# A change to a kernel

A Trainium2 kernel in raw Bass. Each change is traced through the code before it is run; then its result is given, and at the end why.

## The inputs

From the reference program:

~~~python
kernel_name = 'mk_macaron_d1_jaxref_r8_b0f5b7'
~~~

The reference program's inputs, by name, type and shape:

~~~text
L0_attn_x: float32 [16, 256, 128]
L0_attn_W_attn: float32 [128, 384]
L0_attn_b_attn: float32 [384]
L0_attn_W_proj: float32 [128, 128]
L0_attn_b_proj: float32 [128]
L0_ffn_Wg: float32 [16, 128]
L0_ffn_bg: float32 [16]
L0_ffn_Wgu: float32 [16, 128, 256]
L0_ffn_bgu: float32 [16, 256]
L0_ffn_Wd: float32 [16, 128, 128]
L0_ffn_bd: float32 [16, 128]
~~~

## The kernel

This version passes the check below. Parts that the changes do not touch are left out, as marked.

~~~python
from contextlib import ExitStack
import numpy as np
import concourse.bass as bass
from concourse import mybir
F32 = mybir.dt.float32
F32R = mybir.dt.float32r
BF16 = mybir.dt.bfloat16
I32 = mybir.dt.int32
U32 = mybir.dt.uint32
ALU = mybir.AluOpType
ACT = mybir.ActivationFunctionType
AX = mybir.AxisListType
P = 128
B, T, C = 16, 256, 128
N = B * T
NT = N // P
QUAD = 4
# ... lines 18 to 20 left out
E, TOPK, F = 16, 2, 128
ROW = C + 1
# ... lines 23 to 29 left out
EW = 2 * F + C
NEG = -1e30
H, D = 16, 8
SCALE = D ** -0.5
GRP = 4
# ... lines 35 to 41 stand in the diff
K_ID, K_TRI = 0, 128
K_E, K_BASE, K_ROW, K_ROW128, K_BASEP = 256, 272, 288, 289, 290
K_U = 291
K_MQ, K_MK = 323, 451
K_SEL = 579
K_EW = K_SEL + GRP * P
K_NUM = K_EW + E
K_NONE = K_NUM + NT * TOPK
K_W = K_NONE + TILES
def shape_constants():
# ... lines 52 to 63 left out
    e = np.arange(E)
    k[:E, K_U:K_U + E] = e[:, None] <= e[None, :]
    k[:E, K_U + E:K_U + 2 * E] = e[:, None] < e[None, :]
# ... lines 67 to 74 stand in the diff
        self.eng, self.sem, self.count, self.turns = eng, sem, 0, 0
    def mark(self, ins):
        ins.then_inc(self.sem, 1)
        self.count += 1
        return self.count + self.turns
    def wait(self, value=None):
        self.eng.wait_ge(self.sem, self.count + self.turns if value is None else value)
# ... lines 82 to 88 left out
def build_block(nc, x, w_g, b_g, w_gu, w_d, b_gu, b_d, b_attn, b_proj, w_attn, w_proj, konst, out):
    ctx = ExitStack()
    with ctx:
        def sb(name, shape, dt=F32):
            return ctx.enter_context(nc.sbuf_tensor(name, shape, dt))
        def sem(name):
            return ctx.enter_context(nc.semaphore(name))
        banks = ctx.enter_context(nc.psum_tensor("banks", [P, 8, 512], F32))
        bank = [banks[:, i, :] for i in range(8)]
# ... lines 98 to 102 left out
        kc = sb("konst_sb", [P, K_W])
        ident = kc[:, K_ID:K_ID + P]
        tri = sb("tri", [P, P], BF16)
        ones = sb("ones", [P, P], BF16)
# ... lines 107 to 109 left out
        w_all = sb("w_experts", [P, E * EW])
        zeros = sb("zeros", [P, ROW])
        NB = E + 1
        bias_in = sb("bias_in", [NB, EW])
        bias_hi = sb("bias_hi", [NB, EW], BF16)
# ... lines 115 to 122 stand in the diff
        rstd = sb("rstd", [P, NT])
        neghalf = sb("neghalf", [P, NT])
        xnT = sb("xnT", [P, 2, QUAD * P])
        lg = sb("lg", [P, NQ, QUAD, E])
        mx = sb("mx", [P, NT, 8])
# ... lines 128 to 162 left out
        ysb_rows = sb("ysb", [P, QUAD * TOPK * ROW])
        ysb = ysb_rows[:, 0:UNROLL * C].rearrange("p (k i c) -> p k i c", k=DUOS, i=2)
        w_in = sb("w_attn_sb", [P, 3 * C])
        w_out = sb("w_proj_sb", [P, C])
        bqk = sb("bqk", [P, 2])
# ... lines 168 to 174 stand in the diff
        a_rs = sb("a_rs", [P, QUAD])
        xa = xnT[:, 0, :].rearrange("p (n c) -> p n c", n=QUAD)
        xaT = xnT[:, 1, :]
        parts = [sb(f"{n}_parts", [P, 3, QUAD * P], BF16) for n in "qk"]
# ... lines 179 to 191 stand in the diff
        a_yg = yg_rows.rearrange("p n c -> p (n c)")[:, 0:QUAD * TOPK * C].rearrange("p (n c) -> p n c", c=C)
        row_bufs = [buf.rearrange("p (n k) c -> p n k c", k=TOPK) for buf in (xt, yg_rows, spare_rows.rearrange("p (n c) -> p n c", c=ROW))]
# ... lines 194 to 205 left out
        def router_step(s, unit_of_first):
            q, odd = divmod(s - unit_of_first, 2)
# ... lines 208 to 214 stand in the diff
        s_bias3 = sem("s_bias3")
        s_setup = sem("s_setup")
# ... lines 217 to 256 left out
        s_asetup = sem("s_asetup")
# ... lines 258 to 275 left out
        a_vs = sem("a_vs")
        a_s = sem("a_s")
        a_s_low = sem("a_s_low")
        a_st_low = sem("a_st_low")
        a_max = sem("a_max")
        a_mTp = sem("a_mTp")
        a_mT = sem("a_mT")
        a_st = sem("a_st")
# ... lines 284 to 290 stand in the diff
        a_stack = [sem(f"a_stack{i}") for i in range(2)]
        x_t = x.rearrange("(n p) c -> p n c", p=P)
# ... lines 293 to 296 left out
        def stack_all(sp):
            def stack_pair(turn, half):
# ... lines 299 to 301 left out
                for which in range(2):
                    sp.wait_ge(a_low[which], x + 1)
                    if which == 0 and not first:
                        sp.wait_ge(a_st, scored)
                    src, dst = parts[which], stack_dram[which][half]
                    if which == 0:
                        for a in range(2):
                            sp.dma_start(dst[:, 3 * a:3 * a + 3, :], src[:, a:a + 1, :].to_broadcast([P, 3, QUAD * P])).then_inc(a_spread[0], 16)
                        sp.dma_start(dst[:, 6:8, :], src[:, 2:3, :].to_broadcast([P, 2, QUAD * P])).then_inc(a_spread[0], 16)
# ... lines 311 to 314 left out
                for which in range(2):
                    sp.wait_ge(a_spread[which], x * 48 + 48)
                    sp.dma_start(stack[which][:, half, :, :], stack_dram[which][half].rearrange("(m r) p t -> (r p) m t", m=H // 2)).then_inc(a_stack[half], 16)
# ... lines 318 to 327 left out
        def _(sp):
            sp.dma_start(xr[:, 0:QUAD, :], x_t[:, 0:QUAD, :]).then_inc(s_x[0], 16)
            sp.dma_start(kc[:, :], konst).then_inc(s_const, 16)
# ... lines 331 to 350 left out
            for f in range(2):
# ... lines 352 to 377 left out
                with sp.Fori(1, TURNS) as t:
                    for k in range(DUOS):
                        sp.wait_ge(s_goes, t * DUOS + (k + 1 - DUOS) + f * PAIRS)
                        sp.wait_ge(s_xTp, t * DUOS + (k + 1 - DUOS) + f * PAIRS)
                        if k % 2 == 0:
                            rows = rows_of_tiles(t, 2 * k)
# ... lines 384 to 394 left out
        def _(pool):
# ... lines 396 to 398 left out
            for f in range(2):
                if f == 1:
# ... lines 401 to 405 left out
                    def parts_of_pair(x):
                        for which in range(2):
# ... lines 408 to 411 left out
                            nc.gpsimd.tensor_tensor(parts[which][:, 2, :], rest[which][:, :], parts[which][:, 1, :],
                                                    ALU.subtract).then_inc(a_low[which], 1)
# ... lines 414 to 451 left out
                        scatter(q)
                if f == 0:
# ... lines 454 to 460 stand in the diff
                        pool.wait_ge(s_ysb[k], t)
                        for i in range(2):
# ... lines 463 to 467 left out
        def attention_scalar(act, router):
            def evac_xT(x):
                act.wait_ge(a_Tp, x + 1)
                nc.scalar.activation(xaT[:, :], bank[7][:, :], ACT.Identity).then_inc(a_xT, 1)
            def high(which, x):
                act.wait_ge(a_made[which], x + 1)
                beyond_first(act, a_spread[which], x * 48)
# ... lines 475 to 487 stand in the diff
                nc.scalar.activation(pT[:, s % 2, :],
# ... lines 489 to 496 stand in the diff
            high(1, 0)
            evac_v(0, 0)
            evac_xT(1)
            evac_max(0, 0)
            def unit(t, s):
                t, s = t + s // UNITS, s % UNITS
# ... lines 503 to 508 stand in the diff
                if steps.k is not None:
                    high(1, steps.k)
                if steps.v is not None:
                    evac_v(steps.v, steps.half)
                if steps.x is not None:
                    evac_xT(steps.x)
                if steps.sums is not None:
                    evac_sums(steps.sums)
# ... lines 517 to 522 stand in the diff
            nc.scalar.activation(bias3.rearrange("p (a c) -> p a c", c=C), zeros[:, 0:C].unsqueeze(1).to_broadcast([P, NB * EW // C, C]),
                                 ACT.Identity).then_inc(s_bzero, 1)
            for f in range(2):
                def copy_rows(q):
                    act.wait_ge(s_xn, f * NQ + q + 1)
                    nc.scalar.activation(rows_of(f, q)[:, :, 1, 0:C], rows_of(f, q)[:, :, 0, 0:C], ACT.Identity).then_inc(s_copy, 1)
                def evac_xn(q):
# ... lines 530 to 534 left out
                    nc.scalar.activation(xnT_of(f, q), bank[7] if merged(f, q) else bank[q % 2], ACT.Identity).then_inc(s_xnT, 1)
# ... lines 536 to 548 left out
                nc.scalar.activation(wts[:, 1, :], gap[:, :], ACT.Sigmoid, scale=-1.0).then_inc(s_wts, 1)
# ... lines 550 to 558 left out
                def copy_weights(t, k):
# ... lines 560 to 564 left out
                    for i in range(2):
                        last = nc.scalar.activation(w_tile[:, 2 * k + i, :], w_all[:, bass.ds(experts[key][k % 2 * 2 + i], EW)], ACT.Identity)
# ... lines 567 to 581 left out
        def attention_vector(dve, ch, router):
            def row(x, i):
                return xr[:, bass.ds(x * QUAD + i, 1), :].rearrange("p a c -> p (a c)")
            def combine(x):
                dve.wait_ge(a_got, (x + 1) * 16)
                for k in range(TOPK):
                    for i in range(QUAD):
                        last = nc.vector.scalar_tensor_tensor(out=row(x, i), in0=a_yg[:, TOPK * i + k, :], scalar=wts[:, k, bass.ds(x * QUAD + i, 1)],
# ... lines 590 to 592 left out
                    if k < TOPK - 1:
                        ch.wait()
                last.then_inc(a_comb, 1)
            def settle():
                ch.wait()
                ch.mark(nc.vector.memset(spare[:, :], 0.0))
            def stats(x):
# ... lines 600 to 606 left out
                ch.wait()
                nc.vector.tensor_scalar(a_ve[:, :], a_mv[:, :, 1], EPS, None, ALU.add).then_inc(a_veps, 1)
            def normalise(x):
                dve.wait_ge(a_rstd, x + 1)
                beyond_first(dve, a_Tp, x)
                for i in range(QUAD):
                    last = nc.vector.tensor_scalar(xa[:, i, :], row(x, i), a_mv[:, i, 0:1], a_rs[:, i:i + 1], ALU.subtract, ALU.mult)
                last.then_inc(a_xn, 1)
            def split_rest(which, x):
                dve.wait_ge(a_high[which], x + 1)
                beyond_first(dve, a_low[which], x)
                nc.vector.scalar_tensor_tensor(out=rest[which][:, :], in0=bank[7][:, :], scalar=bqk[:, which:which + 1],
                                               in1=parts[which][:, 0, :], op0=ALU.add, op1=ALU.subtract).then_inc(a_rest[which], 1)
            def row_max(t, s):
                n = t * UNITS + s
# ... lines 622 to 647 stand in the diff
                nc.vector.tensor_tensor(rows, bank[7][:, 0:QT * C], rows, ALU.add).then_inc(a_x2, 1)
            for x in range(2):
# ... lines 650 to 652 left out
                if x == 0:
                    for which in range(2):
# ... lines 655 to 657 left out
                        ch.wait()
                        nc.vector.tensor_tensor(parts[which][:, 2, :], rest[which][:, :], parts[which][:, 1, :],
                                                ALU.subtract).then_inc(a_low[which], 1)
            row_max(0, 0)
            row_max(0, 1)
            def unit(t, s):
# ... lines 664 to 666 left out
                if steps.scores_next:
                    row_max(*after(t, s, 2))
                if steps.q is not None:
                    split_rest(0, steps.q)
# ... lines 671 to 688 stand in the diff
            ch = Chain(dve, s_vec)
            def setup():
                dve.wait_ge(s_const, 48)
                nc.vector.tensor_copy(tri[:, :], kc[:, K_TRI:K_TRI + P]).then_inc(s_setup, 1)
                ch.mark(nc.vector.memset(ones[:, :], 1.0))
                nc.vector.memset(spread[:, :], -1.0 / C).then_inc(s_setup, 1)
                nc.vector.memset(share[:, :], 1.0 / C).then_inc(s_setup, 1)
                ch.mark(nc.vector.tensor_copy(utri[:, :], kc[0:E, K_U:K_U + 2 * E]))
                ch.mark(nc.vector.memset(macc[:, :, :], 0.0))
                nc.vector.tensor_copy(identb[:, :], ident).then_inc(s_asetup, 1)
                nc.vector.tensor_copy(mask_q[:, :], kc[:, K_MQ:K_MQ + P]).then_inc(s_asetup, 1)
                nc.vector.tensor_copy(mask_k[:, :], kc[:, K_MK:K_MK + P]).then_inc(s_asetup, 1)
# ... lines 701 to 707 stand in the diff
                        dve.wait_ge(s_x[q], 16)
                    else:
# ... lines 710 to 712 left out
                    ch.wait()
                    for t in range(QUAD * q, QUAD * q + QUAD):
                        ch.mark(nc.vector.bn_aggr(mv[:, t, :], st6[:, t, :]))
                def variances(q0, q1):
                    ch.wait()
                    ts = slice(QUAD * q0, QUAD * q1)
                    nc.vector.tensor_scalar(veps[:, ts], mv[:, ts, 1], EPS, None, ALU.add).then_inc(s_veps, 1)
                def normalise(q):
# ... lines 721 to 725 left out
                    for t in range(QUAD * q, QUAD * q + QUAD):
                        last = nc.vector.tensor_scalar(rows_of(f, q)[:, t - QUAD * q, 0, 0:C], xr[:, t, :], mv[:, t, 0:1], rstd[:, t:t + 1],
                                                       ALU.subtract, ALU.mult)
                    last.then_inc(s_xn, 1)
                reads = {}
                def read(q, what, ins):
                    if merged(f, q):
                        ins.then_inc(s_read, 1)
# ... lines 734 to 736 left out
                def after_read(q, what):
                    if merged(f, q):
                        dve.wait_ge(s_read, reads[what, q])
                    else:
                        ch.wait()
# ... lines 742 to 883 left out
                def gate(t, k):
# ... lines 885 to 890 left out
                    ch.wait()
                    nc.vector.scalar_tensor_tensor(out=gT[:, k, :], in0=ups, scalar=1.0, in1=gated, op0=ALU.add, op1=ALU.mult).then_inc(s_gated, 1)
                def targets(t, k):
                    for i in range(2):
                        dve.wait_ge(s_xt[2 * k + i], (t + 1 + f * TURNS) * 16)
                    nc.vector.tensor_tensor(going[:, 2 * k:2 * k + 2], xt[:, 2 * k:2 * k + 2, C],
                                            kc[:, bass.ds(t * UNROLL + (K_NONE + 2 * k), 2)], ALU.min).then_inc(s_goes, 1)
                def evac_y(t, k):
# ... lines 899 to 902 left out
                    ch.wait()
# ... lines 904 to 908 left out
                for q in range(NQ):
                    dve.wait_ge(s_got[q], 16)
                    for k in range(TOPK):
                        for t in range(q * QUAD, (q + 1) * QUAD):
                            ins = nc.vector.scalar_tensor_tensor(out=xr[:, t, :], in0=last_results[:, t, k * C:(k + 1) * C],
# ... lines 914 to 916 left out
                        if k < TOPK - 1:
                            ch.wait()
                    ins.then_inc(s_comb, 1)
        def attention_tensor(pe, router):
            pe.wait_ge(s_watt, 64)
            pe.wait_ge(s_asetup, 5)
            def rows_T(x):
                pe.wait_ge(a_xn, x + 1)
                for i in range(QUAD):
                    last = nc.tensor.transpose(bank[7][:, i * P:(i + 1) * P], xa[:, i, :], ident)
                last.then_inc(a_Tp, 1)
            def project(which, x):
                if which == 0:
# ... lines 930 to 939 stand in the diff
            def head(s, g):
                v, j = s // GRP, slot_of(s, g)
                r = j % 2 * HALF
                return slice(r, r + HALF), v // 2, 2 * g + j // 2, v % 2 * T
            def scores(t, s):
# ... lines 945 to 1015 stand in the diff
                if j == 0:
# ... lines 1017 to 1038 stand in the diff
            pe.wait_ge(a_rest[0], 1)
            project(1, 0)
            pe.wait_ge(a_rest[1], 1)
            values(0)
            pe.wait_ge(a_vs, 1)
# ... lines 1044 to 1047 left out
            max_T(0, 0)
            def bank7_read(t, s):
                steps = Steps(t, s)
# ... lines 1051 to 1056 stand in the diff
                return isinstance(t, int) and t == TURNS_A - 1
            def bank7_free(t, s):
                if last_turn(t) and router_step(s, 2) is not None:
                    pe.wait_ge(s_xnT, NQ + router_step(s, 2) + 1)
                elif last_turn(t) and (router_step(s, 3) is not None or router_step(s, 5) is not None):
                    pe.wait_ge(s_read, read_until(s))
                else:
                    bank7_read(t, s)
            def unit(t, s):
                t0, s0 = t, s
# ... lines 1067 to 1069 left out
                if steps.scores_next:
                    scores(*after(t, s, 2))
                if steps.max_next:
                    if s0 > 0:
                        bank7_free(*after(t0, s0 - 1, 0))
# ... lines 1075 to 1085 stand in the diff
                    project(1, steps.k)
                if steps.v is not None:
# ... lines 1088 to 1093 stand in the diff
                    weigh_values(*after(t0, s0 - 1, 0))
                if last_turn(t) and any(router_step(s, first) is not None for first in (2, 3, 5)):
                    bank7_read(t, s)
                    router(s)
# ... lines 1098 to 1103 stand in the diff
            pe.wait_ge(s_const, 48)
            for f in range(2):
                def transposes(q):
# ... lines 1107 to 1109 left out
                    to = bank[7] if merged(f, q) else bank[q % 2]
                    for i in range(QUAD):
                        last = nc.tensor.transpose(to[:, i * P:(i + 1) * P], rows_of(f, q)[:, i, 0, 0:C], ident)
                    last.then_inc(s_xnTp, 1)
                def logits(q):
# ... lines 1115 to 1117 left out
                    for i in range(QUAD):
                        last = nc.tensor.matmul(logits_bank(f, q)[:, i * E:(i + 1) * E], xnT_of(f, q)[:, i * P:(i + 1) * P], wg[:, :],
                                                start=True, stop=True)
                    last.then_inc(s_logit, 1)
                def ranks(q):
# ... lines 1123 to 1133 left out
                    nc.tensor.matmul(o.rearrange("p (n e) -> p n e", n=QUAD), ones[:, :],
                                     macc[:, q, :].unsqueeze(1).to_broadcast([P, QUAD, E]), start=False, stop=True).then_inc(s_rank, 1)
# ... lines 1136 to 1144 left out
                def column_sums(n):
# ... lines 1146 to 1150 left out
                    for i in range(2):
                        o, at = bank[6 + n % 2][:, i * 2 * F:(i + 1) * 2 * F], (2 * n + i) * EW
                        nc.tensor.matmul(o, share[0:3, :], bias3[0:3, at:at + 2 * F], start=True, stop=False)
                        last = nc.tensor.matmul(o, spread[:, :], w_all[:, at:at + 2 * F], start=False, stop=True)
# ... lines 1155 to 1178 left out
                def turn_x(t, k):
                    for i in range(2):
                        pe.wait_ge(s_xt[2 * k + i], (t + 1 + f * TURNS) * 16)
                    for i in range(2):
                        last = nc.tensor.transpose(bank[k % 2][:, i * P:(i + 1) * P], xt[:, 2 * k + i, 0:C], ident)
# ... lines 1184 to 1189 left out
                def gate_up(t, k):
# ... lines 1191 to 1194 left out
                    for i in range(2):
                        for which in range(2):
                            for h in range(2):
                                at = which * 2 * P + i * P
                                last = nc.tensor.matmul(bank[2 + k % 2][h * HALF:(h + 1) * HALF, at:at + P],
                                                        w_tile[:, 2 * k + i, which * F + h * HALF:which * F + (h + 1) * HALF],
                                                        xT[:, k % 2, i * P:(i + 1) * P], start=True, stop=True)
                    last.then_inc(s_gu, 1)
                def down(t, k):
                    n = t * DUOS + k + f * PAIRS
                    pe.wait_ge(s_gated, n + 1)
                    for i in range(2):
                        for h in range(2):
                            last = nc.tensor.matmul(bank[6 + k % 2][h * HALF:(h + 1) * HALF, i * C:(i + 1) * C],
                                                    gT[:, k, i * P + h * HALF:i * P + (h + 1) * HALF],
                                                    w_tile[:, 2 * k + i, 2 * F:EW], start=False, stop=i == 1)
                    last.then_inc(s_y, 1)
                expert_pipeline(pe, (1, turn_x), (4, down_bias), (2, gate_up), (4, down))
class Steps:
    def __init__(self, t, s):
        v, j = s // GRP, s % GRP
        b = t * SLOTS + v
        last = isinstance(t, int) and t == TURNS_A - 1
        half = v // 2
        self.half = 1 - half
        def pair(ahead):
# ... lines 1221 to 1225 left out
        self.divide = self.add = self.combine = self.normalise = None
        if v % 2 == 0:
# ... lines 1228 to 1231 left out
            if j == 3:
                self.combine = pair(2)
        else:
            if j == 0:
                self.v, self.normalise = pair(1), pair(2)
            if j == 1:
# ... lines 1238 to 1244 stand in the diff
def after(t, s, ahead):
    return t + (s + ahead) // UNITS, (s + ahead) % UNITS
def attention_loop(eng, unit, chain):
# ... lines 1248 to 1252 left out
            unit(t, s)
    if chain:
# ... lines 1255 to 1261 stand in the diff
    return nc.values_load_multi_w_load_instructions(table, engines=[eng.engine], min_val=0, max_val=most,
                                                    skip_runtime_bounds_check_because="the table is made on the chip")[1]
def beyond_first(eng, sem, value):
    if not isinstance(value, int) or value > 0:
        eng.wait_ge(sem, value)
def expert_pipeline(eng, *steps, chain=None):
    def slot(t, k, from_turn, to_turn):
        for behind, step in steps:
            pair = k - behind
# ... lines 1271 to 1288 left out
def kernel(**inputs):
# ... lines 1290 to 1292 left out
    parts = {
# ... lines 1294 to 1296 left out
        "w_gu": w["L0_ffn_Wgu"].reshape(E, C, F, 2).transpose(1, 0, 3, 2).reshape(C, E * 2 * F),
        "w_d": w["L0_ffn_Wd"].transpose(1, 0, 2).reshape(F, E * C),
        "b_gu": w["L0_ffn_bgu"].reshape(E, F, 2).transpose(0, 2, 1).reshape(E, 2 * F),
        "b_d": w["L0_ffn_bd"],
# ... lines 1301 to 1307 stand in the diff
    arrays, aps = {}, {}
    for name, a in parts.items():
# ... lines 1310 to 1315 left out
~~~

## The check

Each version is built for the chip and then run in the instruction-level simulator with its race detector on. The run must end, and the outputs must be finite and agree with the reference within bounds. A version can fail by a data race, a semaphore race, a deadlock, NaN or inf, wrong values, a read of memory that it has not written, or a refusal by the build. The simulator fills memory that was never written with NaN and refuses most reads of bytes that still belong to an earlier tile.

## Change 1, to the kernel above

~~~diff
--- before.py
+++ after.py
@@ -35,7 +35,9 @@
 QT = T // P
 HALF = P // 2
 PARTS = HALF // D
-ROWS_V = HALF + D
+QUARTER = P // 4
+MAXP = 2
+MAXROWS = HALF + MAXP * GRP
 SLOTS = 4
 UNITS = SLOTS * GRP
 TURNS_A = B // SLOTS
@@ -67,8 +69,9 @@
     k[:, K_MQ:K_MQ + P] = np.where(p[None, :] > p[:, None], NEG, 0)
     k[:, K_MK:K_MK + P] = np.where(p[:, None] > p[None, :], NEG, 0)
     for g in range(GRP):
-        for part in range(3):
-            k[part * GRP + g, K_SEL + g * P:K_SEL + (g + 1) * P] = 1
+        for part in range(MAXP):
+            for half in range(2):
+                k[half * HALF + part * GRP + g, K_SEL + g * P:K_SEL + (g + 1) * P] = 1
     return k
 class Chain:
     def __init__(self, eng, sem):
@@ -115,8 +118,11 @@
         bias_mid = sb("bias_mid", [NB, EW], BF16)
         bias_lo = sb("bias_lo", [NB, EW], BF16)
         bias3 = sb("bias3", [P, NB * EW], BF16)
-        vz = sb("values_spread", [P, SLOTS * QT * GRP, GRP * ROWS_V])
-        rows = vz.rearrange("p a w -> p (a w)")[:, 0:NT * TOPK * ROW].rearrange("p (n k c) -> p n k c", n=NT, k=TOPK)
+        by_token = sb("by_token", [P, NT * TOPK * ROW])
+        rows = by_token.rearrange("p (n k c) -> p n k c", n=NT, k=TOPK)
+        VW = 6 * 2 * D
+        vz = by_token[:, 0:SLOTS * QT * GRP * VW].rearrange("p (a w) -> p a w", w=VW)
+        vz_pairs = vz.rearrange("p a (j t w) -> p (a j) t w", t=3, w=2 * D)
         st6 = sb("st6", [P, NT, 6])
         mv = sb("mv", [P, NT, 2])
         veps = sb("veps", [P, NT])
@@ -168,7 +174,7 @@
         identb = sb("identb", [P, P], BF16)
         mask_q = sb("mask_q", [P, P], BF16)
         mask_k = sb("mask_k", [P, P], BF16)
-        select = sb("select", [3 * GRP, GRP, P], BF16)
+        select = sb("select", [MAXROWS, GRP, P], BF16)
         a_st6 = sb("a_st6", [P, QUAD, 6])
         a_mv = sb("a_mv", [P, QUAD, 2])
         a_ve = sb("a_ve", [P, QUAD])
@@ -179,13 +185,13 @@
         rest = [buf.rearrange("p a n f -> p (a n f)") for buf in (sig, upc)]
         stack = [sb(f"{n}_stack", [P, SLOTS // 2, H // 2, QUAD * P], BF16) for n in "qk"]
         mraw = sb("mraw", [P, QT, GRP])
-        mrest = sb("mrest", [P, QT, GRP])
-        mparts = sb("mparts", [P, QT, 3, GRP], BF16)
-        mT = sb("mT", [3 * GRP, 2, QT * P], BF16)
+        mparts = sb("mparts", [P, QT, MAXP, GRP], BF16)
+        mT = sb("mT", [MAXROWS, 2, QT * P], BF16)
         pT = sb("pT", [P, 2, 3 * GRP * P])
         w_tile = pT.rearrange("p a w -> p (a w)").rearrange("p (u w) -> p u w", u=UNROLL)
         ysum = sb("ysum", [P, QT * 2 * P])
-        rsum = sb("rsum", [P, QT * 2 * P])
+        rsum = sb("rsum", [P, QT * H])
+        yn = sb("yn", [P, QT * C])
         yT = sb("yT", [P, QT * P])
         spare = sb("spare", [P, 1])
         yg_rows = sb("yg", [P, QUAD * TOPK, ROW])
@@ -208,7 +214,7 @@
             return q if not odd and 0 <= q < MERGED else None
         def read_until(s):
             return sum(2 * q + first <= s for q in range(MERGED) for first in (3, 5))
-        last_results = vz.rearrange("p a w -> p (a w)")[:, 0:NT * TOPK * C].rearrange("p (n c) -> p n c", n=NT)
+        last_results = by_token[:, 0:NT * TOPK * C].rearrange("p (n c) -> p n c", n=NT)
         s_const = sem("s_const")
         s_wexp = sem("s_wexp")
         s_x = [sem(f"s_x{i}") for i in range(NQ)]
@@ -284,7 +290,11 @@
         a_exp = sem("a_exp")
         a_pv = sem("a_pv")
         a_ysum = sem("a_ysum")
-        a_y = sem("a_y")
+        a_read = sem("a_read")
+        a_ytok = sem("a_ytok")
+        a_yn = sem("a_yn")
+        a_ych = sem("a_ych")
+        a_yT = sem("a_yT")
         s_vz = sem("s_vz")
         a_proj = sem("a_proj")
         a_x2 = sem("a_x2")
@@ -454,7 +464,7 @@
                     pool.wait_ge(s_scat, 16 * NT * TOPK)
                     nc.gpsimd.memset(vz[:, :, :], 0.0).then_inc(s_pool, 1)
                     pool.wait_ge(s_pool, 3)
-                    nc.gpsimd.memset(vz[:, :, :].rearrange("p a (j w) -> p a j w", j=GRP)[:, :, :, P // 4:P // 4 + D], 1.0).then_inc(s_vz, 1)
+                    nc.gpsimd.memset(vz_pairs[:, :, 0:3:2, D:2 * D], 1.0).then_inc(s_vz, 1)
                 with pool.Fori(f * TURNS + 1, (f + 1) * TURNS + 1) as t:
                     for k in range(DUOS):
                         pool.wait_ge(s_pool, 2)
@@ -475,13 +485,13 @@
                 nc.scalar.activation(parts[which][:, 0, :], bank[7][:, :], ACT.Identity, bias=bqk[:, which:which + 1]).then_inc(a_high[which], 1)
             def evac_v(x, half):
                 act.wait_ge(a_v, x + 1)
-                to = vz[:, half * 2 * QT * GRP:(half + 1) * 2 * QT * GRP, :].rearrange("p a (j w) -> p a j w", j=GRP)
-                nc.scalar.activation(to[:, :, :, 0:D], bank[7][:, :].rearrange("p (a j d) -> p a j d", j=GRP, d=D), ACT.Identity).then_inc(a_vs, 1)
+                to = vz_pairs[:, half * 4 * QT * GRP:(half + 1) * 4 * QT * GRP, 0:3:2, 0:D]
+                nc.scalar.activation(to, bank[7][:, :].rearrange("p (a j d) -> p a j d", j=2, d=D), ACT.Identity).then_inc(a_vs, 1)
             def evac_max(t, s):
                 n = t * UNITS + s
                 act.wait_ge(a_mTp, n + 1)
                 beyond_first(act, a_st, n - 1)
-                nc.scalar.activation(mT[:, s % 2, :], bank[7][0:3 * GRP, 0:QT * P], ACT.Identity, scale=-1.0).then_inc(a_mT, 1)
+                nc.scalar.activation(mT[:, s % 2, :], bank[7][0:MAXROWS, 0:QT * P], ACT.Identity, scale=-1.0).then_inc(a_mT, 1)
             def exp(t, s):
                 n = t * UNITS + s
                 act.wait_ge(a_st, n + 1)
@@ -489,8 +499,11 @@
                                      banks[:, 3:6, :].rearrange("p a q -> p (a q)"), ACT.Exp, scale=SCALE).then_inc(a_exp, 1)
             def evac_sums(b):
                 act.wait_ge(a_pv, (b + 1) * GRP)
-                act.wait_ge(a_y, b * 2 + 2)
+                act.wait_ge(a_ytok, b + 1)
                 nc.scalar.activation(ysum[:, :], bank[6][:, :], ACT.Identity).then_inc(a_ysum, 1)
+            def evac_y_channels(b):
+                act.wait_ge(a_ych, b + 2)
+                nc.scalar.activation(yT[:, :], bank[7][:, QT * P:2 * QT * P], ACT.Identity).then_inc(a_yT, 1)
             act.wait_ge(s_vz, 1)
             evac_xT(0)
             high(0, 0)
@@ -503,6 +516,8 @@
                 steps = Steps(t, s)
                 if steps.max_next:
                     evac_max(*after(t, s, 1))
+                if steps.project is not None:
+                    evac_y_channels(steps.project)
                 exp(t, s)
                 if steps.q is not None:
                     high(0, steps.q)
@@ -517,6 +532,7 @@
                 router(t, s)
             attention_loop(act, unit, None)
             evac_sums(B - 1)
+            evac_y_channels(B - 1)
         @block.scalar
         def _(act):
             act.wait_ge(s_pool, 1)
@@ -622,26 +638,20 @@
                 dve.wait_ge(a_s, n + 1)
                 beyond_first(dve, a_mTp, n)
                 ch.mark(nc.vector.tensor_reduce(mraw[:, 0, :], bank[0][:, :].rearrange("p (g k) -> p g k", g=GRP), AX.X, ALU.max))
-                ch.mark(nc.vector.tensor_reduce(mraw[:, 1, :].rearrange("p (x a) -> p a x", a=2), banks[:, 1:3, :].rearrange("p a (x k) -> p a x k", x=2),
-                                                AX.X, ALU.max))
+                nc.vector.tensor_reduce(mraw[:, 1, :].rearrange("p (x a) -> p a x", a=2), banks[:, 1:3, :].rearrange("p a (x k) -> p a x k", x=2),
+                                        AX.X, ALU.max).then_inc(a_read, 1)
                 ch.wait()
+                dve.wait_ge(a_read, n + 1)
                 ch.mark(nc.vector.tensor_copy(mparts[:, :, 0, :], mraw[:, :, :]))
                 ch.wait()
-                ch.mark(nc.vector.tensor_tensor(mrest[:, :, :], mraw[:, :, :], mparts[:, :, 0, :], ALU.subtract))
+                nc.vector.tensor_tensor(mparts[:, :, 1, :], mraw[:, :, :], mparts[:, :, 0, :], ALU.subtract).then_inc(a_max, 1)
+            def divide(b):
+                dve.wait_ge(a_ytok, b + 2)
+                by_head = bank[7][:, :].rearrange("p (a w) -> p a w", w=2 * D)
+                ch.mark(nc.vector.reciprocal(rsum[:, :], by_head[:, :, D]))
                 ch.wait()
-                ch.mark(nc.vector.tensor_copy(mparts[:, :, 1, :], mrest[:, :, :]))
-                ch.wait()
-                nc.vector.tensor_tensor(mparts[:, :, 2, :], mrest[:, :, :], mparts[:, :, 1, :], ALU.subtract).then_inc(a_max, 1)
-            def divide(b, half):
-                if half == 0:
-                    dve.wait_ge(a_ysum, b + 2)
-                c = slice(half * T, (half + 1) * T)
-                ch.mark(nc.vector.reciprocal(rsum[:, c], ysum[:, c]))
-                ch.wait()
-                for i in range(2):
-                    g, r = 2 * half + i, i * HALF
-                    last = nc.vector.tensor_tensor(yT[g * 32:(g + 1) * 32, :], ysum[r:r + 32, c], rsum[r + 32:r + 64, c], ALU.mult)
-                last.then_inc(a_y, 1)
+                nc.vector.tensor_tensor(yn.rearrange("p (a d) -> p a d", d=D), by_head[:, :, 0:D], rsum[:, :].unsqueeze(2).to_broadcast([P, QT * H, D]),
+                                        ALU.mult).then_inc(a_yn, 1)
             def add_attention(b):
                 dve.wait_ge(a_proj, b + 2)
                 rows = xs[:, bass.ds((b + 1) * QT, QT), :].rearrange("p n c -> p (n c)")
@@ -671,18 +681,17 @@
                 if steps.k is not None:
                     split_rest(1, steps.k)
                 if steps.divide is not None:
-                    divide(steps.divide, s % GRP - 1)
-                if steps.add is not None:
-                    add_attention(steps.add)
+                    divide(steps.divide)
                 if steps.combine is not None:
                     combine(steps.combine)
                     stats(steps.combine)
                 if steps.normalise is not None:
                     normalise(steps.normalise)
+                if steps.add is not None:
+                    add_attention(steps.add)
                 router(t, s, False)
             attention_loop(dve, unit, (ch, ATT_CHAIN))
-            for half in range(2):
-                divide(B - 1, half)
+            divide(B - 1)
             add_attention(B - 1)
         @block.vector
         def _(dve):
@@ -701,7 +710,7 @@
                 nc.vector.memset(zeros[:, C:ROW], float(2 * (N * TOPK + TILES * P))).then_inc(s_number, 1)
                 nc.vector.memset(ysum[:, :], 1.0).then_inc(a_ysum, 1)
                 nc.vector.memset(xs[:, 0:QT, :], 0.0).then_inc(s_asetup, 1)
-                nc.vector.tensor_copy(select[:, :, :].rearrange("p a k -> p (a k)"), kc[0:3 * GRP, K_SEL:K_SEL + GRP * P]).then_inc(s_asetup, 1)
+                nc.vector.tensor_copy(select[:, :, :].rearrange("p a k -> p (a k)"), kc[0:MAXROWS, K_SEL:K_SEL + GRP * P]).then_inc(s_asetup, 1)
             for f in range(2):
                 def stats(q):
                     if f == 0:
@@ -930,10 +939,12 @@
                     pe.wait_ge(a_xT, x + 1)
                 nc.tensor.matmul(bank[7][:, :], w_in[:, which * C:(which + 1) * C], xaT[:, :], start=True, stop=True).then_inc(a_made[which], 1)
             def values(x):
+                nc.tensor.matmul(bank[7].rearrange("p (n c) -> p n c", c=C), ones[0:3, :],
+                                 bias3[0:3, E * EW:E * EW + C].unsqueeze(1).to_broadcast([3, QUAD, C]), start=True, stop=False)
                 for i in range(QUAD):
-                    o = bank[7][:, i * C:(i + 1) * C]
-                    nc.tensor.matmul(o, ones[0:3, :], bias3[0:3, E * EW:E * EW + C], start=True, stop=False)
-                    last = nc.tensor.matmul(o, xaT[:, i * P:(i + 1) * P], w_in[:, 2 * C:3 * C], start=False, stop=True)
+                    for h in range(2):
+                        last = nc.tensor.matmul(bank[7][h * HALF:(h + 1) * HALF, i * C:(i + 1) * C], xaT[:, i * P + h * HALF:i * P + (h + 1) * HALF],
+                                                w_in[:, 2 * C:3 * C], start=False, stop=i == QUAD - 1)
                 last.then_inc(a_v, 1)
             def slot_of(s, g):
                 return s % GRP ^ g % 2
@@ -945,71 +956,83 @@
                 n, v, j = t * UNITS + s, s // GRP, s % GRP
                 if j == 0 and v % 2 == 0:
                     pe.wait_ge(a_stack[v // 2], (t + 1) * 32)
-                beyond_first(pe, a_max, n)
+                beyond_first(pe, a_read, n)
                 q, k = stack
-                nc.tensor.matmul(bank[0].rearrange("p (g k) -> p g k", g=GRP), identb[:, :],
-                                 mask_q[:, :].unsqueeze(1).to_broadcast([P, GRP, P]), start=True, stop=False)
-                for a in range(2):
-                    nc.tensor.matmul(bank[1 + a].rearrange("p (g k) -> p g k", g=2)[:, :, P:T], identb[:, :],
-                                     mask_q[:, :].unsqueeze(1).to_broadcast([P, 2, P]), start=True, stop=False)
                 def early(g):
                     r, pair, m, o = head(s, g)
                     return nc.tensor.matmul(bank[0][:, g * P:(g + 1) * P], q[r, pair, m, o:o + P], k[r, pair, m, o:o + P],
-                                            start=False, stop=g == GRP - 1)
+                                            start=g == 0, stop=False)
                 def late(g):
                     r, pair, m, o = head(s, g)
-                    for kt in range(QT):
-                        c = g // 2 * T + kt * P
-                        ins = nc.tensor.matmul(bank[1 + g % 2][:, c:c + P], q[r, pair, m, o + P:o + T], k[r, pair, m, o + kt * P:o + (kt + 1) * P],
-                                               start=False, stop=g // 2 == 1 and kt == 1)
-                    return ins
+                    c = g // 2 * T
+                    return nc.tensor.matmul(bank[1 + g % 2][:, c:c + T], q[r, pair, m, o + P:o + T], k[r, pair, m, o:o + T],
+                                            start=g // 2 == 0, stop=False)
+                late(1)
                 early(0)
-                late(1)
                 early(2).then_inc(a_s_low, 1)
                 late(3)
                 late(0)
                 pe.wait_ge(a_s_low, n + 1)
                 early(1)
                 late(2)
-                early(3).then_inc(a_s, 1)
+                early(3)
+                nc.tensor.matmul(bank[0].rearrange("p (g k) -> p g k", g=GRP), identb[:, :],
+                                 mask_q[:, :].unsqueeze(1).to_broadcast([P, GRP, P]), start=False, stop=True)
+                for a in range(2):
+                    last = nc.tensor.matmul(bank[1 + a].rearrange("p (g k) -> p g k", g=2)[:, :, P:T], identb[:, :],
+                                            mask_q[:, :].unsqueeze(1).to_broadcast([P, 2, P]), start=False, stop=True)
+                last.then_inc(a_s, 1)
             def max_T(t, s):
                 n = t * UNITS + s
                 pe.wait_ge(a_max, n + 1)
                 for qt in range(QT):
-                    last = nc.tensor.matmul(bank[7][0:3 * GRP, qt * P:(qt + 1) * P], mparts[:, qt, :, :].rearrange("p a g -> p (a g)"),
-                                            identb[:, :], start=True, stop=True)
+                    for r in (0, HALF):
+                        last = nc.tensor.matmul(bank[7][r:r + MAXP * GRP, qt * P:(qt + 1) * P], mparts[:, qt, :, :].rearrange("p a g -> p (a g)"),
+                                                identb[:, :], start=True, stop=True)
                 last.then_inc(a_mTp, 1)
             def weights(t, s):
                 n = t * UNITS + s
                 pe.wait_ge(a_mT, n + 1)
                 beyond_first(pe, a_exp, n)
                 q, k = stack
-                for g in range(GRP):
-                    nc.tensor.matmul(bank[3 + g % 2][:, g // 2 * T:(g // 2 + 1) * T], select[:, g, :], mT[:, s % 2, :], start=g // 2 == 0, stop=False)
-                    nc.tensor.matmul(bank[5][:, g * P:(g + 1) * P], select[:, g, :], mT[:, s % 2, P:T], start=g == 0, stop=False)
-                for a in range(2):
-                    nc.tensor.matmul(bank[3 + a].rearrange("p (g k) -> p g k", g=2)[:, :, 0:P], identb[:, :],
-                                     mask_k[:, :].unsqueeze(1).to_broadcast([P, 2, P]), start=False, stop=False)
-                nc.tensor.matmul(bank[5].rearrange("p (g k) -> p g k", g=GRP), identb[:, :],
-                                 mask_k[:, :].unsqueeze(1).to_broadcast([P, GRP, P]), start=False, stop=False)
+                def maxima(g):
+                    r = slot_of(s, g) % 2 * HALF
+                    return slice(r, r + MAXP * GRP)
+                def less_first(g):
+                    nc.tensor.matmul(bank[3 + g % 2][:, g // 2 * T:(g // 2 + 1) * T], select[maxima(g), g, :], mT[maxima(g), s % 2, :],
+                                     start=g // 2 == 0, stop=False)
+                def less_last(g):
+                    nc.tensor.matmul(bank[5][:, g * P:(g + 1) * P], select[maxima(g), g, :], mT[maxima(g), s % 2, P:T], start=g == 0, stop=False)
                 def first_keys(g):
                     r, pair, m, o = head(s, g)
                     c = g // 2 * T
-                    return nc.tensor.matmul(bank[3 + g % 2][:, c:c + T], k[r, pair, m, o:o + P], q[r, pair, m, o:o + T],
-                                            start=False, stop=g // 2 == 1)
+                    nc.tensor.matmul(bank[3 + g % 2][:, c:c + T], k[r, pair, m, o:o + P], q[r, pair, m, o:o + T], start=False, stop=False)
                 def last_keys(g):
                     r, pair, m, o = head(s, g)
                     return nc.tensor.matmul(bank[5][:, g * P:(g + 1) * P], k[r, pair, m, o + P:o + T], q[r, pair, m, o + P:o + T],
-                                            start=False, stop=g == GRP - 1)
+                                            start=False, stop=False)
+                less_first(1)
+                less_last(0)
+                less_last(2)
+                less_first(3)
                 last_keys(0)
+                last_keys(2).then_inc(a_st_low, 1)
                 first_keys(1)
-                last_keys(2).then_inc(a_st_low, 1)
+                less_first(0)
                 first_keys(3)
+                less_first(2)
+                pe.wait_ge(a_st_low, n + 1)
+                less_last(1)
                 first_keys(0)
-                pe.wait_ge(a_st_low, n + 1)
+                less_last(3)
                 last_keys(1)
                 first_keys(2)
-                last_keys(3).then_inc(a_st, 1)
+                last_keys(3)
+                for a in range(2):
+                    nc.tensor.matmul(bank[3 + a].rearrange("p (g k) -> p g k", g=2)[:, :, 0:P], identb[:, :],
+                                     mask_k[:, :].unsqueeze(1).to_broadcast([P, 2, P]), start=False, stop=True)
+                nc.tensor.matmul(bank[5].rearrange("p (g k) -> p g k", g=GRP), identb[:, :],
+                                 mask_k[:, :].unsqueeze(1).to_broadcast([P, GRP, P]), start=False, stop=True).then_inc(a_st, 1)
             def weigh_values(t, s):
                 n, v, j = t * UNITS + s, s // GRP, s % GRP
                 pe.wait_ge(a_exp, n + 1)
@@ -1017,22 +1040,36 @@
                     pe.wait_ge(a_ysum, t * SLOTS + (v + 1))
                     if v % 2 == 0:
                         pe.wait_ge(a_vs, t * 2 + (v // 2 + 1))
-                for g in range(GRP):
-                    r, c = g % 2 * HALF, g // 2 * T
-                    for kt in range(QT):
-                        at = slot_of(s, g) * HALF
-                        of_head = vz[:, (v * QT + kt) * GRP + g, at:at + HALF]
+                for kt in range(QT):
+                    for g in range(GRP):
+                        slot = slot_of(s, g)
+                        at = slot // 2 * 6 * D + slot % 2 * 2 * D
+                        of_head = vz[:, (v * QT + kt) * GRP + g, at:at + QUARTER]
+                        c = slot // 2 * T
                         c0 = (g % 2 * 2 + g // 2) * T
                         w = pT[:, s % 2, c0:c0 + T] if kt == 0 else pT[:, s % 2, GRP * T + g * P:GRP * T + (g + 1) * P]
-                        last = nc.tensor.matmul(bank[6][r:r + HALF, c + kt * P:c + T], of_head, w,
-                                                start=j == 0 and g < 2 and kt == 0, stop=j == GRP - 1 and g >= 2 and kt == 1)
+                        last = nc.tensor.matmul(bank[6][g * QUARTER:(g + 1) * QUARTER, c + kt * P:c + T], of_head, w,
+                                                start=j == 0 and kt == 0, stop=j == GRP - 1 and kt == 1)
                 last.then_inc(a_pv, 1)
+            def tokens_first(b):
+                pe.wait_ge(a_ysum, b + 2)
+                for qt in range(QT):
+                    for h in range(2):
+                        last = nc.tensor.transpose(bank[7][:, (qt * 2 + h) * P:(qt * 2 + h + 1) * P], ysum[:, h * T + qt * P:h * T + (qt + 1) * P], ident)
+                last.then_inc(a_ytok, 1)
+            def channels_first(b):
+                pe.wait_ge(a_yn, b + 2)
+                for qt in range(QT):
+                    last = nc.tensor.transpose(bank[7][:, (QT + qt) * P:(QT + qt + 1) * P], yn[:, qt * C:(qt + 1) * C], ident)
+                last.then_inc(a_ych, 1)
             def project_out(b):
-                pe.wait_ge(a_y, b * 2 + 4)
+                pe.wait_ge(a_yT, b + 2)
+                nc.tensor.matmul(bank[7][:, 0:QT * C].rearrange("p (n c) -> p n c", c=C), ones[0:3, :],
+                                 bias3[0:3, E * EW + C:E * EW + 2 * C].unsqueeze(1).to_broadcast([3, QT, C]), start=True, stop=False)
                 for i in range(QT):
-                    o = bank[7][:, i * C:(i + 1) * C]
-                    nc.tensor.matmul(o, ones[0:3, :], bias3[0:3, E * EW + C:E * EW + 2 * C], start=True, stop=False)
-                    last = nc.tensor.matmul(o, yT[:, i * P:(i + 1) * P], w_out[:, :], start=False, stop=True)
+                    for h in range(2):
+                        last = nc.tensor.matmul(bank[7][h * HALF:(h + 1) * HALF, i * C:(i + 1) * C], yT[:, i * P + h * HALF:i * P + (h + 1) * HALF],
+                                                w_out[:, :], start=False, stop=i == QT - 1)
                 last.then_inc(a_proj, 1)
             rows_T(0)
             project(0, 0)
@@ -1051,6 +1088,8 @@
                 for step, sem_read in ((steps.q, a_rest[0]), (steps.k, a_rest[1]), (steps.v, a_vs), (steps.x, a_xT)):
                     if step is not None:
                         pe.wait_ge(sem_read, step + 1)
+                if steps.divide is not None:
+                    pe.wait_ge(a_yn, steps.divide + 2)
                 if steps.project is not None:
                     pe.wait_ge(a_x2, steps.project + 2)
             def last_turn(t):
@@ -1075,11 +1114,13 @@
                     else:
                         pe.wait_ge(a_mT, 1)
                     max_T(*after(t, s, 1))
+                elif s0 > 0:
+                    bank7_free(*after(t0, s0 - 1, 0))
+                if steps.project is not None:
+                    channels_first(steps.project)
                 weights(t, s)
                 if steps.max_next:
                     pe.wait_ge(a_mT, n + 2)
-                elif s0 > 0:
-                    bank7_free(*after(t0, s0 - 1, 0))
                 if steps.q is not None:
                     project(0, steps.q)
                 if steps.k is not None:
@@ -1088,6 +1129,8 @@
                     values(steps.v)
                 if steps.x is not None:
                     rows_T(steps.x)
+                if steps.divide is not None:
+                    tokens_first(steps.divide)
                 if steps.project is not None:
                     project_out(steps.project)
                 if s0 > 0:
@@ -1098,6 +1141,8 @@
             attention_loop(pe, unit, None)
             weigh_values(TURNS_A - 1, UNITS - 1)
             bank7_free(TURNS_A - 1, UNITS - 1)
+            tokens_first(B - 1)
+            channels_first(B - 1)
             project_out(B - 1)
         @block.tensor
         def _(pe):
@@ -1238,7 +1283,7 @@
                 self.x = pair(2)
         if j == 0 and (not isinstance(b, int) or b > 0):
             self.sums = b - 1
-        if j in (1, 2):
+        if j == 2:
             self.divide = b - 1
         if j == 3:
             self.project = self.add = b - 1
@@ -1255,7 +1300,7 @@
         chain[0].end(TURNS_A - 1)
     for s in range(1, UNITS):
         unit(TURNS_A - 1, s)
-ATT_CHAIN = 116
+ATT_CHAIN = 64
 def root_of(q):
     return next(group for group, (lo, hi) in enumerate(GROUPS) if lo <= q < hi)
 def registers(nc, eng, table, most):
@@ -1301,7 +1346,7 @@
         "b_attn": w["L0_attn_b_attn"].reshape(3, C),
         "b_proj": w["L0_attn_b_proj"].reshape(1, C),
         "w_attn": w["L0_attn_W_attn"],
-        "w_proj": w["L0_attn_W_proj"],
+        "w_proj": w["L0_attn_W_proj"].reshape(GRP, 2, 2, D, C).transpose(1, 0, 2, 3, 4).reshape(C, C),
         "konst": shape_constants(),
     }
     nc = bacc.Bacc("TRN2", target_bir_lowering=False, num_devices=1)
~~~

### Trace

1. Hunks, in order.
   - Constants: `ROWS_V` goes; `QUARTER`=32, `MAXP`=2, `MAXROWS`=72 come.
   - `K_SEL` rows sit at 0..7 and 64..71.
   - `by_token` replaces `vz`'s storage (`rows`, `vz`, `vz_pairs`, `last_results` are views).
   - `select`, `mparts`, `mT` are resized; `mrest` goes; `rsum` shrinks; `yn` is new.
   - Semaphores: `a_y` goes; `a_read`, `a_ytok`, `a_yn`, `a_ych`, `a_yT` come.
   - Pool writes ones through `vz_pairs`.
   - ACT: `evac_v`, `evac_max` (72 rows of bank 7), `evac_sums` and new `evac_y_channels`.
   - DVE: `row_max`, `divide`, order of `add`, `select` copy.
   - PE: `values`, `scores` (banks 0-2), `max_T` (7), `weights` (3-5), `weigh_values` (6), `tokens_first`, `channels_first`, `project_out` (7), waits around bank 7.
   - `divide` runs at j==2; `ATT_CHAIN` is 64; `w_proj` is permuted.

2. Space. `by_token` is 32·2·129 = 8256 fp32 against 32·288 = 9216 before. `vz` needs 32·96 = 3072 of them. `rsum` falls from 512 to 32 and `yn` adds 256. The total shrinks.

3. Values layout. `vz_pairs` is [P, 64, 3, 16]. Each half has 32 pairs, and `0:3:2, 0:D` gives [P,32,2,8], matching the bank's 32·2·8 = 512. An even slot reads 32 columns from t=0 (value, ones, zeros); an odd slot reads from t=1 (zeros, value, ones). The outputs therefore land at partition 32g + 16·(slot%2), column 256·(slot//2). The zero memset precedes the ones under `pool.wait_ge(s_pool, 3)`, and ACT waits on `s_vz`.

4. Bank 6 bits. `start=j == 0 and kt == 0` fires once per g, each in its own quadrant. The zero region is bank × quadrant, so no g clears another. At j=0 both possible slots use columns 0:256; at j=2 columns 256:512 still have clear bits and are overwritten; j=3 adds to them. Correct.

5. Scores. Does putting the mask last break accumulation? `early(0)` starts bank 0, `late(1)` bank 2, `late(0)` bank 1; the other heads find clear bits, and the masks add. For s=0, g even uses rows 0..63 and g odd rows 64..127; bank 0 changes row tile only after `pe.wait_ge(a_s_low, n + 1)`. Banks 1 and 2 each keep one row tile until the full-height masks. The opening wait is `a_read`, raised by the second reduce; DVE is FIFO and that reduce follows the first. Nothing else in banks 0-2 is read.

6. `row_max`. The first reduce has a mark and the second raises `a_read`; both are waited for before the copy. The subtraction waits for the copy and raises `a_max`. Rewriting `mparts` waits on `a_mTp >= n`. Does dropping the third part hurt? The same `mT` is subtracted in numerator and denominator, so its error cancels. Marks per turn: row_max goes from 5 to 2 (−48), divide from 2 to 1 per slot (−4): 116−52 = 64, as stated.

7. `weights`. For s=0, `less_first(1)` starts bank 4, `less_last(0)` bank 5, `less_first(0)` bank 3. Bank 5 uses the low row tile until `a_st_low`, then the high one. `select` and `mT` share the slice 0..7 or 64..71. `evac_max` copies rows 0..71, with 8..63 holding old finite bank 7 contents; no matmul reads those rows.

8. Output chain counts. The `ysum` memset makes `a_ysum` 1. For b=−1: `tokens_first` waits 1, `a_ytok`=1; `divide` waits 1, `a_yn`=1; `channels_first` waits 1; `evac_y_channels` waits `a_ych` 1; `project_out` waits `a_yT` 1. `evac_sums(0)` waits `a_ytok` 1. A middle b=4 waits 6 throughout; b=15 waits 17, which is 1 + 16. ACT at j=3 needs `a_ych`, which PE raises before `weights`, so no cycle appears. `yn` and `yT` are rewritten only after later PE instructions behind their last readers.

9. Channel order. `yn` is (h, g, t, d) per token tile; `w_proj.reshape(GRP,2,2,D,C).transpose(1,0,2,3,4)` gives the same order. The sum is column D=8 of each group of 16. `divide` has one PSUM tensor input and one SBUF input, which is legal.

10. `values` and `project_out` use one starting bias matmul over all their columns, then half-height accumulations into disjoint quadrants. The bits are set as needed.

11. Bank 7 at j=2. `tokens_first` fills all 512 columns; the following `bank7_read` waits `a_yn` before `max_T`. Whether q or k share j=2 lies in left-out lines of `Steps`; nothing is concluded from that.

12. Bank 7 at j=3, take t=0, s=7 (b=1, project=0). The PE order is `max_T(*after(t, s, 1))`, then `channels_first(0)`, then `weights`, and only then `pe.wait_ge(a_mT, n + 2)`. `max_T` writes columns 0:256 and raises `a_mTp` to 9. ACT's `evac_max` for unit 8 then reads `bank[7][0:MAXROWS, 0:QT * P]`. `channels_first` writes `bank[7][:, (QT + qt) * P:...]`, columns 256:512, all partitions.

13. Does any wait put the read before that write? `channels_first` waits only `a_yn >= 2`. That came from `divide(0)` in the previous unit and was already demanded by `bank7_free` ahead of `max_T`, so it passes at once. `weights` waits `a_mT >= n + 1`, the previous maximum, and stands later. `a_mT >= n + 2` is the wait that would certify this evacuation, and it follows the transposes.

14. Do disjoint columns close it? The Trainium skill's PSUM page says two engines on the same bank and quadrant collide even at different columns, with a TensorE write against a ScalarE read among the measured pairs. Here quadrants 0, 1 and 2 are shared. The reader starts when `max_T` finishes, exactly when PE goes on to the transposes, so overlap is likely. It recurs at j=3 wherever `max_next` holds; the line setting that flag is left out, but it must cover units such as s=7, since the next unit's `weights` needs the next `a_mT`.

15. The remaining bank 7 accesses are ordered: `project_out` waits on `a_yT`, which ACT raises after both evacuations; the add raises `a_x2`, which `bank7_read` waits for. The tail calls follow `bank7_free`.

16. Weighing: arithmetic, counts and layouts hold on the printed lines. The one fault is the unordered bank 7 pair, `channels_first` against `evac_max`, met first at unit 3 of the first turn. The forecast is a PSUM bank conflict; the remaining doubt is whether the detector judges by bank or only by bytes.

Verdict before the run: it fails with a data race (chance of passing: 30 in 100).

### Result

The version failed with a data race.

~~~text
PsumBankConflict: PSUM bank conflict (core 0): Activation READ(banks) and the earlier PE WRITE(banks) both use PSUM bank 7, partitions 0-31, and nothing orders them: the earlier instruction is PE instruction #964 and engine Activation is only synchronized with PE instructions through #962.
Prior Instruction I-5526 :  PE Matmult out=[dt.float32@banks_set+3968:[[4096, 128], [1, 128]]] in=[dt.float32@konst_sb_set:[[1251, 128], [1, 128]], dt.float32@yn_set+128:[[256, 128], [1, 128]]] start_tensor_calc=True stop_tensor_calc=True is_transpose=True tile_size=(128, 128) tile_position=(0, 0)  update:S[a_ych]++1
Current Instruction I-1606 : ACT Activation wait:S[a_st]>=R[Activation_tmp_1573] out=[dt.bfloat16@mT_set:[[512, 72], [1, 256]]] in=[dt.float32@banks_set+3584:[[4096, 72], [1, 256]], 0, -1, 0] func=ActivationFunctionType.Identity  update:S[a_mT]++1
~~~

## Trying a fix

Steps 12 to 14 found this: PE #964 (`banks_set+3968`, column 384 of bank 7) is the second transpose of `channels_first`; the 72-partition Activation read is `evac_max`, ordered only through `max_T` (#962). The transposes need `a_mT >= n + 2` before them.

~~~diff
--- before.py
+++ after.py
@@ -1118,4 +1118,6 @@
                     bank7_free(*after(t0, s0 - 1, 0))
                 if steps.project is not None:
+                    if steps.max_next:
+                        pe.wait_ge(a_mT, n + 2)
                     channels_first(steps.project)
                 weights(t, s)
~~~

The wait puts `evac_max` before both transposes. It closes no cycle: `evac_max` for the next unit needs `max_T`, already issued, and `a_st >= n`, raised by the previous `weights`. ACT reaches `evac_y_channels` only afterwards. No count or space changes, and the later equal wait passes at once. The doubt is a second fault in the new output chain or in the last turn, where the left-out router lines share bank 7. Chance of passing: 83 in 100.

The patched version passed the check.

The pass confirms that the wait before the transposes removes the conflict, and no later fault appears; no chip ran the patched version. The patch cures the fault and keeps the whole change. It gives up one overlap: at `j == 3`, where `max_next` holds, `weights` now also waits behind `evac_max`. Putting the transposes below the later equal wait would leave `weights` free of that.

## Why change 1 failed

The rule that decides comes from the Trainium skill's PSUM page: two engines collide by bank and quadrant, whatever the columns. Before the change the printed writes to bank 7 that follow `max_T` in a unit, such as those of `project` and `project_out`, stood below the wait for the evacuated maximum.

A chip is exposed too: that page measured a TensorE write against a ScalarE read raising `PSUM_COLLISION`, with wrong data mostly returned to the reader. This kernel on a chip: not run.

The trace in hindsight. The forecast was right, and deciding steps 12, 13 and 14 hold. At s=7, `weights` waits `a_mT >= 8`, and the certifying value 9 was demanded only afterwards.

Recounted: 32·2·129 = 8256, 32·96 = 3072, 116 − 48 − 4 = 64, and `b + 2` = 17 for b = 15.

Step 11 left a doubt on hidden `Steps` lines, and step 14 leaned on the hidden line that sets `max_next`; the pass of the patched version shows no fault there. Step 16's "unit 3 of the first turn" is not named by the message. Its remaining doubt is settled: the detector judges by bank and partitions, since columns 384:512 were refused against 0:256.

To carry over. When a matmul or transpose is added to a PSUM bank and quadrant that another engine evacuates, find the wait that orders the two: either the new write comes after the evacuation has finished, or the evacuation starts after the new write has finished. Using other columns of the same bank and quadrant does not replace that wait.
